# A change to a kernel

A Trainium2 kernel in raw Bass. Each change is traced through the code before it is run; then its result is given, and at the end why.

## The inputs

From the reference program:

~~~python
kernel_name = 'mk_prb_d2_jaxref_r4_43e25d'
~~~

The reference program's inputs, by name, type and shape:

~~~text
L0_attn_x: float32 [2, 2048, 256]
L0_attn_norm1_w: float32 [256]
L0_attn_W_in: float32 [256, 1064]
L0_attn_conv_w: float32 [544, 3]
L0_attn_conv_b: float32 [544]
L0_attn_dt_bias: float32 [8]
L0_attn_A_log: float32 [8]
L0_attn_D: float32 [8]
L0_attn_norm_gate_w: float32 [512]
L0_attn_W_out: float32 [512, 256]
L0_attn_norm2_w: float32 [256]
L0_attn_mlp_w1: float32 [256, 1024]
L0_attn_mlp_b1: float32 [1024]
L0_attn_mlp_w2: float32 [1024, 256]
L0_attn_mlp_b2: float32 [256]
L0_ffn_Wq: float32 [256, 256]
L0_ffn_routers: float32 [255, 256]
L0_ffn_leaf_keys: float32 [256, 256]
L0_ffn_leaf_values: float32 [256, 256]
L0_ffn_Wout_w: float32 [256, 256]
L0_ffn_Wout_b: float32 [256]
L1_attn_in_proj_w: float32 [1156, 256]
L1_attn_conv_w: float32 [640, 1, 4]
L1_attn_conv_b: float32 [640]
L1_attn_dt_bias: float32 [4]
L1_attn_A_log: float32 [4]
L1_attn_D_param: float32 [4]
L1_attn_norm_w: float32 [512]
L1_attn_out_proj_w: float32 [256, 512]
L1_ffn_Wr: float32 [256, 8]
L1_ffn_W1: float32 [8, 256, 1024]
L1_ffn_b1: float32 [8, 1024]
L1_ffn_W2: float32 [8, 1024, 256]
L1_ffn_b2: float32 [8, 256]
~~~

## The kernel

This version passes the check below. Parts that the changes do not touch are left out, as marked.

~~~python
import concourse.bass as bass
from concourse import mybir
from contextlib import ExitStack
P = 128
D = 256
KD = D // P
DI = 512
T = 512
CH = 4
NB, SEQ = 2, 2048
NT = NB * SEQ
STEPS = NT // T
TILES = NT // P
# ... lines 14 to 19 left out
BUNCH = 16
NH1 = 4
NR = NE + NH1
# ... lines 23 to 37 left out
    def __init__(self, sem, per, base=0):
        self.sem, self.per, self.base = sem, per, base
    def wait_ge(self, eng, step, n):
        value = step * self.per + n
        if isinstance(value, int) and value <= 0:
            return
        eng.wait_ge(self.sem, value + self.base if self.base else value)
def counted(signal, per):
    return Signal(signal.sem, per, signal.base + STEPS * signal.per)
class Chain:
    def __init__(self, sem, per, base=0):
# ... lines 49 to 56 left out
    def put(self, ins):
        self.n += 1
        ins.then_inc(self.links.sem, 1)
# ... lines 60 to 63 left out
class Layer:
    def __init__(self, name, taps, state, heads, cpart, tree):
        self.name, self.taps, self.state, self.heads, self.cpart = name, taps, state, heads, cpart
        self.hp = DI // heads
# ... lines 68 to 75 left out
        for c in range(CH):
            if c + 1 < CH:
                order += [f"z{c+1}", f"xt{c+1}"]
            order += [f"inter{c}", f"state{c}"]
# ... lines 80 to 87 left out
def program(nc, d, out):
    ctx = ExitStack()
    with ctx:
        def sb(name, shape, dt=fp32):
            return ctx.enter_context(nc.sbuf_tensor(name, shape, dt))
# ... lines 93 to 99 left out
        def sig(name, per=1):
            return Signal(sem(name), per)
        SC = sb("SC", [P, TILES, NE])
# ... lines 103 to 108 left out
        W = []
# ... lines 110 to 129 left out
        W0BIG = sb("m0big", [P, 3, KD * DI])
# ... lines 131 to 143 left out
        hits = sb("hits", [P, TILES, NE], bf16)
# ... lines 145 to 149 left out
        w1h0 = sb("w1h0", [P, HID], fp32r)
        xb = sb("xb", [P, CH, D])
        xo = sb("xo", [P, CH, D])
        nT = sb("nT", [P, KD, T])
        xp = sb("xp", [P, CH, D])
        h = sb("h", [P, CH, D])
        h2Tl = sb("h2Tl", [P, KD, T], fp32r)
        w1h2 = sb("w1h2", [P, HID // 2], fp32r)
        lT = sb("lT", [P, KD, T])
        routing_pad = sb("routing_pad", [P, D])
        dts = sb("dts", [P, 8, CH * 8])
        ex = sb("ex", [P, 3, CH * 8])
        dtv = sb("dtv", [P, 3, CH * 8])
        mv = sb("mv", [P, CH, 2])
        st6 = sb("st6", [P, CH, 6])
        ve = sb("ve", [P, 2 * CH])
        rs = sb("rs", [P, 2 * CH])
        gs = sb("gs", [P, 2, CH])
        xn = sb("xn", [P, CH, D])
        xin = sb("xin", [P, CH, D])
        hT = sb("hT", [P, KD, T])
        xbuf = sb("xbuf", [P, 5, T + 4])
        u = sb("u", [P, 5, T])
# ... lines 173 to 179 stand in the diff
        E = sb("E", [P, 2, 8 * P])
        Xsb = sb("Xsb", [P, 2, DI])
        Xdt = sb("Xdt", [P, 2, DI])
        Xs = sb("Xs", [P, 2, DI])
        XD = sb("XD", [P, 2, DI])
        Bs = sb("Bs", [P, 2, 64])
        yb = sb("yb", [P, 2, DI])
        junk = sb("junk", [P, DI], bf16)
        ssq = sb("ssq", [P, 2 * CH])
        ry = sb("ry", [P, 2 * CH])
        yT = sb("yT", [P, CH, P])
        lp = sb("lp", [P, 2, CH, LEAVES // 2])
        leaf = sb("leaf", [P, CH, LEAVES])
        h2Th = under("h2Th", [P, KD, T], fp32r)
        h2T = sb("h2T", [P, KD, T])
        w1h3 = under("w1h3", [P, T], fp32r, skip=T)
        tt = sb("tt", [P, 2, T])
        am = sb("am", [P, HB, T])
        UB, CB = (u, am[:, 0:5, :]), (Ct, am[0:64, 5, :])
        lp1 = lp[:, :, :, :].rearrange("p a c n -> p (a c n)")
        EX = lp1[:, 0:384].rearrange("p (j n) -> p j n", j=3)
        DT, WEND, ADT, DA = (lp1[:, 384 + P * k:384 + P * (k + 1)] for k in range(4))
        leaf1 = leaf[:, :, :].rearrange("p c n -> p (c n)")
        SCT, G8, Q8 = leaf1[:, 0:256], leaf1[:, 256:384], leaf1[:, 384:392]
        dAT = E[:, 0, 512:512 + P]
        id4 = tt[:, 0, :]
# ... lines 206 to 211 stand in the diff
        wq, wrT, lvT, woT = (am[:, k, :].rearrange("p (k n) -> p k n", k=KD) for k in range(4))
        nst = sb("nst", [P, 6])
        nmv = sb("nmv", [P, CH, 2])
        nve = sb("nve", [P, CH])
        nrs = sb("nrs", [P, CH])
        sm = sb("sm", [P, 3, CH])
        sx = sb("sx", [P, 2, CH, NE])
        mamba_room.close()
        ctx = outer
        IDX = sb("IDX", [P, NE * 8], u32)
        xg = sb("xg", [P, 2, 4, ROW])
        GE = sb("GE", [P, 2, NE, TILES])
        incl = sb("incl", [P, 2, NE, TILES])
        posx = sb("posx", [P, 2, NE, TILES])
        reset = sb("reset", [P, 2, NE, TILES])
        sel = sb("sel", [P, NE, TILES])
        hif = sb("hif", [P, NE, TILES])
        lof = sb("lof", [P, NE, TILES])
        need = sb("need", [P, NE])
        iotaf = sb("iotaf", [P, P])
        iotab = sb("iotab", [P, P], bf16)
        pidx = sb("pidx", [P, 1])
        tidx = sb("tidx", [P, TILES])
        oh8 = sb("oh8", [P, TILES, 8], bf16)
        OHR = sb("OHR", [P, TILES, 16], bf16)
        OL = sb("OL", [P, 2, BUNCH, P], bf16)
# ... lines 238 to 255 left out
        bank = [ctx.enter_context(nc.psum_tensor(f"bank{k}", [P, 512], fp32)) for k in range(8)]
# ... lines 257 to 269 left out
        dA_d = nc.dram_tensor("dA_d", [2 * STEPS, 2 * NH1 * P], fp32).ap()
# ... lines 271 to 281 left out
        prepped = sem("prepped")
# ... lines 283 to 295 left out
        for L in LAYERS[0:1]:
# ... lines 297 to 317 left out
            s.xc = sig(n + "conv_silu", 6)
# ... lines 319 to 325 left out
            s.S = sig(n + "state_ready", CH + 1)
            s.y0 = sig(n + "y_sum_ready", CH)
            s.yg = sig(n + "y_gated", CH)
            s.ssq = sig(n + "y_squares", CH)
            s.ry = sig(n + "y_rms", CH)
            s.yT = sig(n + "yT_ready", CH)
            s.x2 = sig(n + "mixed", CH)
            sets.append(s)
        s0, s1, n = sets[0], Signals(), "m1_"
        s1.f_full = [sig(n + f"front_full{k}", len(LAYERS[1].front) // 2) for k in range(2)]
        s1.head_full = [sem(n + f"head_full{k}") for k in range(2)]
        s1.hT_loaded = [sig(n + f"hT_loaded{q}", 8) for q in range(2)]
        s1.x_loaded = [sig(n + f"x_loaded{q}", 8) for q in range(2)]
        s1.dA_stored, s1.thr_stored, s1.thr_loaded = (sig(n + name, 16) for name in (
            "decays_stored", "threshold_stored", "threshold_loaded"))
        s1.dA_loaded = [sig(n + f"decays_loaded{half}", 16) for half in range(2)]
        s1.e_in, s1.e_out, s1.a, s1.cum_full, s1.ex, s1.w_end, s1.dA, s1.dAT_full = (counted(x, 1) for x in (
            s0.e_in, s0.e_out, s0.a, s0.cum_full, s0.ex, s0.w_end, s0.r, s0.v))
        s1.sct_full, s1.sct, s1.thr = (sig(n + name) for name in (
            "scoresT_full", "scoresT_ready", "threshold_ready"))
        s1.dAT = counted(s0.hT, 2)
        s1.xb, s1.halo, s1.u, s1.xc = (counted(x, per) for x, per in ((s0.xb, 10), (s0.halo, 5), (s0.u, 5), (s0.xc, 6)))
        s1.yo_full = counted(s0.yo_full, 2 * CH)
        (s1.zs, s1.xsb, s1.xdt, s1.xs, s1.g_full, s1.bs, s1.t1, s1.intra_full, s1.y0, s1.yg, s1.ssq, s1.ry,
         s1.yT, s1.x2, s1.S) = (counted(x, CH) for x in (
            s0.zs, s0.xsb, s0.xdt, s0.xs, s0.g_full, s0.bs, s0.t1, s0.intra_full, s0.y0, s0.yg, s0.ssq, s0.ry,
            s0.yT, s0.x2, s0.S))
        s1.E, s1.M, s1.rv = (sig(n + name, CH) for name in ("decays", "mask_ready", "y_var"))
        mv_sig = sig("var_ready")
        rs_sig = sig("rstd_ready")
        xn_sig = sig("xn_ready", CH)
        h_sig = sig("h_ready", CH)
        gs_sig = sig("gate_scale_ready", 2)
        tg_sig = sig("gate_tanh", CH)
        leaf_sig = sig("leaves_ready")
        lT_sig = sig("leavesT_ready", 2)
        b_full = [sig(f"back_full{k}", len(LAYERS[0].back) // 2) for k in range(2)]
        sq2 = sig("x2_squares", CH)
        r2_sig = sig("x2_rms")
        h2_sig = sig("h2_ready", CH)
        h2T_sig = sig("h2T_ready", 2)
        h2Tl_sig = sig("h2T_low_ready", 2)
        xb_sig = sig("residual_ready", CH)
        am_sig = sig("up_silu", HB)
        x1_sig = sig("x1_ready", CH)
        rt_sig = sig("router_read", 2)
        nve_sig = sig("next_var", CH)
        nrs_sig = sig("next_rstd", CH)
        xo_sig = sig("next_xn", CH)
        nT_sig = sig("next_xnT", 2)
        smx_sig = sig("router_shifted")
        dtr_sig = sig("next_dt_kept")
        sme_sig = sig("router_exp")
# ... lines 379 to 427 left out
        def front1(eng, kind, n):
            first = 1 if n == 0 else 2 * n
            later = 2 * n + (3 if n + 1 < TILES1 else 2)
            k, count = {"z": (0, first), "xt": (1, first), "inter": (0, later), "state": (1, later)}[kind]
            s1.f_full[k].wait_ge(eng, 0, count if n >= 0 else 0)
            return bank[k]
        def front_reader(s, name):
# ... lines 435 to 437 left out
            return {"dt": (s.v, 1), "gate": (tg_sig, 2 * n + 2),
                    "bc": (s.xb, 2), "x": (s.xb, 2 * (n + 2)), "z": (s.zs, n + 1), "xt": (s.xsb, n + 1),
                    "inter": (s.t1, n + 1), "state": (s.S, n + 2)}[kind]
# ... lines 441 to 459 left out
        def filled(ins, s, L, name):
            ins.then_inc(s.f_full[front_use(L, name)[0]].sem, 1)
        def back_filled(ins, name):
            ins.then_inc(b_full[back_use(name)[0]].sem, 1)
# ... lines 464 to 473 left out
        def _(sp):
            def load(dst, src, s, n=16):
                sp.dma_start(dst, src).then_inc(s, 16)
            def rows(name, n):
# ... lines 478 to 497 left out
            load(w["dtb"][:, :], rows("m0_dtb", LAYERS[0].heads), w_dt)
            load(w["A"][:, :], rows("m0_alog", LAYERS[0].heads), w_dt)
            square_load(w["x"][:, :, :], "m0_wx", w_x)
            load(w["conv"][:, :, :], d["m0_conv"], w_x)
            load(b2[:, 0, :], rows("b2", D), w_x)
            load(b2[:, 1, :], rows("treeb", D), w_x)
            square_load(w["z"][:, :, :], "m0_wz", w_late)
            load(w["D"][:, :], rows("m0_D", LAYERS[0].heads), w_late)
# ... lines 506 to 517 left out
            load(v["dtb"][:, :], rows("m1_dtb", LAYERS[1].heads), w_rest)
            load(v["A"][:, :], rows("m1_alog", LAYERS[1].heads), w_rest)
            load(v["D"][:, :], rows("m1_D", LAYERS[1].heads), w_rest)
# ... lines 521 to 590 left out
            def load_decays(i, half):
                s1.E.wait_ge(sp, i - 1, 2 * half + 2)
                sp.dma_start(dAB[half], dA_d[2 * i + half].partition_broadcast(P)).then_inc(s1.dA_loaded[half].sem, 16)
# ... lines 594 to 638 left out
        def _(pool):
# ... lines 640 to 659 left out
            def xrows(L, s, i, c):
# ... lines 661 to 663 left out
                if c >= 2:
                    front_wait(pool, L, s, i, f"state{c-2}")
                else:
                    front_wait(pool, L, s, i - 1, f"state{c+2}")
                x3 = Xsb[:, q, :].rearrange("p (h e) -> p h e", h=nh)
                g.tensor_tensor(Xs[:, q, :].rearrange("p (h e) -> p h e", h=nh), x3,
# ... lines 670 to 675 left out
            def y_rms(L, s, i, c, ch):
# ... lines 677 to 679 left out
                ch.put(g.tensor_scalar(ry[:, c:c + 1], ssq[:, c:c + 1], 1.0 / DI, 1e-5, ALU.mult, ALU.add))
# ... lines 681 to 689 left out
            def back_rms(b, ch):
                sq2.wait_ge(pool, b, CH)
                h2_sig.wait_ge(pool, b, 0)
                part = slice(CH, 2 * CH)
# ... lines 694 to 731 left out
            def step0(f, b, n):
                L, s = LAYERS[0], sets[0]
                if b is not None:
                    h2_sig.wait_ge(pool, b, CH)
                    if f is not None:
                        s.xc.wait_ge(pool, f, 6)
# ... lines 738 to 767 left out
            def xrows1(i, c):
                q, n = c % 2, CH * i + c
                hd = slice(NH1 * n, NH1 * (n + 1))
                s1.xsb.wait_ge(pool, i, c + 1)
                s1.w_end.wait_ge(pool, 0, 1)
                front1(pool, "state", n - 2)
                x3 = Xsb[:, q, :].rearrange("p (h e) -> p h e", h=NH1)
                g.tensor_tensor(Xs[:, q, :].rearrange("p (h e) -> p h e", h=NH1), x3,
                                WEND[:, hd].unsqueeze(2).to_broadcast([P, NH1, P]), ALU.mult).then_inc(s1.xs.sem, 1)
# ... lines 777 to 781 left out
            def y_rms1(i, c):
                s1.ssq.wait_ge(pool, i, c + 1)
                s1.x2.wait_ge(pool, i, c - 3)
                g.tensor_scalar(ry[:, c:c + 1], ssq[:, c:c + 1], 1.0 / DI, 1e-5, ALU.mult, ALU.add
# ... lines 786 to 792 left out
            g.iota(tidx[:, :], pattern=[[1, TILES]], base=0, channel_multiplier=0,
# ... lines 794 to 845 left out
        def _(act):
# ... lines 847 to 864 left out
            def conv_silu(L, s, i, j):
                blk = (j - 1) % 5
                s.u.wait_ge(act, i, j + 1)
                if j == 0:
                    n, cp = L.state, L.cpart
                    a.activation(s.Ct_buf[0:n, :], s.u_buf[cp:cp + n, 4, :], ACT.Silu).then_inc(s.xc.sem, 1)
                    a.activation(s.u_buf[0:n, 4, :], s.u_buf[0:n, 4, :], ACT.Silu).then_inc(s.xc.sem, 1)
                else:
                    a.activation(s.u_buf[:, blk, :], s.u_buf[:, blk, :], ACT.Silu).then_inc(s.xc.sem, 1)
# ... lines 874 to 893 left out
            def chunk(L, s, i, c):
# ... lines 895 to 897 left out
                a.activation(zs[:, q, :], p[:, :], ACT.Silu).then_inc(s.zs.sem, 1)
# ... lines 899 to 920 left out
            def up(b, k):
                p = back_wait(act, b, f"up{k}")
                back_wait(act, b - 1, "down3")
                a.activation(am[:, k, :], p[:, :], ACT.Silu, bias=b1[:, k:k + 1]).then_inc(am_sig.sem, 1)
# ... lines 925 to 996 left out
            with act.Fori(2, STEPS - 1) as i:
                step0(i, i - 1, i + 1)
            step0(STEPS - 1, STEPS - 2, None)
            step0(None, STEPS - 1, None)
            act.drain().then_inc(phase, 1)
            act.wait_ge(phase, 5)
            def raw1(i, j):
                blk, n = (j - 1) % 5, 5 * i + j
                p = bank[2 + n % 2]
                act.wait_ge(s1.head_full[n % 2], n // 2 + 1)
                if j == 0:
                    front1(act, "xt", CH * (i - 1) - 1)
                    front1(act, "inter", CH * (i - 1) - 1)
                    s1.g_full.wait_ge(act, i - 2, CH)
                ub, w = UB[i % 2], W[1]["conv"]
                a.activation(ub[:, blk, :], p[:, :], ACT.Identity, bias=w[:, blk, 4:5],
                             scale=w[:, blk, 3:4]).then_inc(s1.xb.sem, 1)
                s1.halo.wait_ge(act, i - 1, j + 1)
                a.activation(xbuf[:, blk, 3:3 + T], p[:, :], ACT.Copy).then_inc(s1.xb.sem, 1)
            def silu1(i, j):
                blk = (j - 1) % 5
                ub, cb = UB[i % 2], CB[i % 2]
# ... lines 1019 to 1025 stand in the diff
                q, n = c % 2, CH * i + c
                p = front1(act, "z", n)
                s1.yg.wait_ge(act, i, c - 1)
                a.activation(zs[:, q, :], p[:, :], ACT.Silu).then_inc(s1.zs.sem, 1)
                p = front1(act, "xt", n)
                s1.xs.wait_ge(act, i, c - 1)
                s1.y0.wait_ge(act, i, c - 1)
                a.activation(Xsb[:, q, :], p[:, :], ACT.Copy).then_inc(s1.xsb.sem, 1)
                s1.intra_full.wait_ge(act, i, c - 1)
                for k in range(NH1):
                    ins = a.activation(Xdt[:, q, P * k:P * (k + 1)], p[:, P * k:P * (k + 1)], ACT.Copy,
                                       scale=DT[:, NH1 * n + k:NH1 * n + k + 1])
                ins.then_inc(s1.xdt.sem, 1)
            def inter_read(i, c):
                q, n = c % 2, CH * i + c
                p = front1(act, "inter", n)
                s1.yo_full.wait_ge(act, i, 2 * (c - 2) + 1)
                s1.ssq.wait_ge(act, i, c - 1)
                for k in range(NH1):
                    ins = a.activation(yb[:, q, P * k:P * (k + 1)], p[:, P * k:P * (k + 1)], ACT.Copy,
                                       scale=EX[:, 0, NH1 * n + k:NH1 * n + k + 1])
                ins.then_inc(s1.t1.sem, 1)
            def square1(i, c):
# ... lines 1049 to 1055 left out
            def high_w1(e, m):
                w1_loaded.wait_ge(act, e, 16)
                up_full.wait_ge(act, 2 * e - 1, 2 * m + 2)
                sl = slice(2 * m * P, 2 * (m + 1) * P)
                a.activation(w1h[:, :, sl], ws1[:, :, sl], ACT.Copy).then_inc(w1_high.sem, 1)
            def high_w2(e, m):
                w2_loaded.wait_ge(act, e, 16)
                down_full.wait_ge(act, 2 * e - 1, 2 * m + 2)
                sl = slice(2 * m, 2 * (m + 1))
                a.activation(w2h[:, sl, :], ws2[:, sl, :], ACT.Copy).then_inc(w2_high.sem, 1)
# ... lines 1066 to 1077 left out
            a.activation(EX, SEG[:, 0:3 * P].rearrange("p (j n) -> p j n", j=3), ACT.Exp).then_inc(s1.ex.sem, 1)
# ... lines 1079 to 1153 left out
        def _(dve):
            v = nc.vector
            count = 0
            def scale(out_, factor):
                nonlocal count
                v.tensor_scalar(out_, out_, factor, None, ALU.mult, ALU.bypass).then_inc(prepped, 1)
# ... lines 1160 to 1163 left out
            v.memset(S[:, :], 0.0).then_inc(prepped, 1)
            v.memset(Ct[:, :], 0.0).then_inc(prepped, 1)
            v.memset(xbuf[:, :, 0:4], 0.0).then_inc(prepped, 1)
            v.memset(Bs[:, :, :], 0.0).then_inc(prepped, 1)
# ... lines 1168 to 1182 left out
            def fused_weights():
# ... lines 1184 to 1186 left out
                for k in range(KD):
                    v.tensor_copy(wg[:, k, :], BACK[k][:, 0:LEAVES]).then_inc(prepped, 1)
                    v.tensor_tensor(wv[:, k, :], BACK[k][:, LEAVES:2 * LEAVES], b2[:, 0, :], ALU.add).then_inc(prepped, 1)
                    count += 2
                assert count == PREPPED_FUSED, count
                dve.wait_ge(prepped, PREPPED_FUSED)
                v.tensor_copy(ID0.rearrange("p (h t) -> p h t", h=4),
                              ident[:, :].unsqueeze(1).to_broadcast([P, 4, P])).then_inc(own, 1)
            def late_weights():
# ... lines 1196 to 1200 left out
                dve.wait_ge(prepped, PREPPED_FIRST)
            def rest_of_weights():
                nonlocal count
                dve.wait_ge(w_rest, 16 * W_REST)
                for k in range(KD):
                    for a in range(2):
                        v.tensor_scalar(W1H[k][a], w1[:, k, a * HID // 2:(a + 1) * HID // 2], n2w[:, k:k + 1], None,
                                        ALU.mult, ALU.bypass).then_inc(prepped, 1)
                        count += 1
                dve.wait_ge(prepped, count)
                for k in range(KD):
                    for a in range(2):
                        v.scalar_tensor_tensor(out=W1L[k][a], in0=w1[:, k, a * HID // 2:(a + 1) * HID // 2],
                                               scalar=n2w[:, k:k + 1], in1=W1H[k][a], op0=ALU.mult,
                                               op1=ALU.subtract).then_inc(prepped, 1)
# ... lines 1216 to 1249 left out
            def conv(L, s, i, j, ch):
# ... lines 1251 to 1253 left out
                for k in range(L.taps - 1):
                    if k:
                        ch.see(dve)
                    ins = v.scalar_tensor_tensor(out=s.u_buf[:, blk, :], in0=xbuf[:, blk, k:k + T],
                                                 scalar=w[:, blk, k:k + 1], in1=s.u_buf[:, blk, :], op0=ALU.mult,
                                                 op1=ALU.add)
                    if k < L.taps - 2:
                        ch.put(ins)
                    else:
                        ins.then_inc(s.u.sem, 1)
# ... lines 1264 to 1276 left out
            def softplus(L, s, i, ch):
                n, w = CH * L.heads, W[LAYERS.index(L)]
                x, _, ratio, square, series, positive, log_decay = (dts[:, k, 0:n] for k in range(7))
                def op(ins):
                    ch.put(ins)
                    ch.see(dve)
# ... lines 1283 to 1298 left out
            def start(L, s, i):
# ... lines 1300 to 1304 left out
                s.S.wait_ge(dve, i, 0)
                v.tensor_scalar(S[:, :], S[:, :], flags[0:64, bass.ds(i, 1)], None,
                                ALU.mult).then_inc(s.S.sem, 1)
# ... lines 1308 to 1331 left out
            def chunk(L, s, i, c, ch):
                q, nh, hp = c % 2, L.heads, L.hp
                s.g_full.wait_ge(dve, i, c + 1)
                if c >= 2:
                    front_wait(dve, L, s, i, f"state{c-2}")
                else:
                    front_wait(dve, L, s, i - 1, f"state{c+2}")
                v.tensor_copy(Bs[:, q, 0:L.state], BTP0[q][:, 0:L.state]).then_inc(s.bs.sem, 1)
# ... lines 1340 to 1353 left out
            def sums(L, s, i, c, ch):
                q, nh, hp, n = c % 2, L.heads, L.hp, 64
                ex3 = s.ex_buf[:, :, c * nh:(c + 1) * nh]
                p = front_wait(dve, L, s, i, f"inter{c}")
# ... lines 1358 to 1367 left out
                s.S.wait_ge(dve, i, c + 1)
                s3 = S[:, :].rearrange("p (h e) -> p h e", h=nh)
# ... lines 1370 to 1376 left out
                p = front_wait(dve, L, s, i, f"state{c}")
                v.tensor_tensor(S[:, :], S[:, :], p[0:n, :], ALU.add).then_inc(s.S.sem, 1)
# ... lines 1379 to 1492 left out
                    v.tensor_tensor(SC[:, bass.ts(b, CH), :], sx[:, 1, :, :],
                                    sm[:, 2, :].unsqueeze(2).to_broadcast([P, CH, NE]),
                                    ALU.mult).then_inc(sc_sig.sem, 1)
                    dveb.end()
            v.memset(dAT0[:, 0:1], 0.0).then_inc(own, 1)
            norm(0)
            dt_weights()
            layer_norm(LAYERS[0], sets[0], 0, x_weights)
            fused_weights()
            late_weights()
            dve.wait_ge(own, 2)
            dt_raw(LAYERS[0], sets[0], 0)
            dt_steps(LAYERS[0], sets[0], 0)
            step0(1, 0, None)
            step0(2, 1, 0)
            with dve.Fori(2, STEPS - 1) as i:
                step0(i + 1, i, i - 1)
            step0(None, STEPS - 1, STEPS - 2)
            rest_of_mixer()
            step0(None, None, STEPS - 1)
            dve.drain().then_inc(phase, 1)
            dve.wait_ge(phase, 5)
            dve1.begin(0)
# ... lines 1516 to 1522 stand in the diff
                v.memset(bits[:, j:j + 1], j + 1).then_inc(prepped, 1)
                v.memset(bitsf[:, j:j + 1], float(j + 1)).then_inc(prepped, 1)
            v.memset(dAT[:, 0:1], 0.0).then_inc(s1.dAT.sem, 1)
            v.tensor_copy(b2s[:, :, :].rearrange("p q n -> p (q n)").rearrange("p (a n) -> p a n", n=64),
                          ident[0:64, 64:P].unsqueeze(1).to_broadcast([64, 8, 64])).then_inc(bias_steps.sem, 1)
            x, e, ratio, square, series, positive, log_decay = L1T
            dtr_sig.wait_ge(dve, STEPS, 0)
            op(v.tensor_tensor(x.rearrange("p (t h) -> p t h", h=NH1), RT[:, :, :],
                               W[1]["dtb"][:, :].unsqueeze(1).to_broadcast([P, TILES, NH1]), ALU.add))
            v.scalar_tensor_tensor(out=e, in0=x, scalar=-1.0, in1=x, op0=ALU.mult, op1=ALU.min
                                   ).then_inc(s1.e_in.sem, 1)
            v.tensor_copy(id4.rearrange("p (h t) -> p h t", h=NH1),
                          ident[:, :].unsqueeze(1).to_broadcast([P, NH1, P])).then_inc(prepped, 1)
            op(v.tensor_reduce(Q8, ident[:, :].rearrange("p (a b) -> p b a", b=NE), AXX, ALU.add))
            v.tensor_copy(G8.rearrange("p (a b) -> p a b", b=NE),
                          Q8.unsqueeze(1).to_broadcast([P, P // NE, NE])).then_inc(prepped, 1)
            s1.e_out.wait_ge(dve, 0, 1)
            op(v.tensor_scalar(square, e, 2.0, None, ALU.add))
            op(v.reciprocal(series, square))
            op(v.tensor_tensor(ratio, e, series, ALU.mult))
            op(v.tensor_tensor(square, ratio, ratio, ALU.mult))
            op(v.tensor_scalar(series, square, 1.0 / 17, None, ALU.mult))
# ... lines 1545 to 1550 left out
            op(v.tensor_tensor(log_decay.rearrange("p (t h) -> p t h", h=NH1), DT.rearrange("p (t h) -> p t h", h=NH1),
                               W[1]["A"][:, :].unsqueeze(1).to_broadcast([P, TILES, NH1]), ALU.mult))
# ... lines 1553 to 1556 left out
            dve.wait_ge(prepped, PREPPED + 11)
            def count(n):
# ... lines 1559 to 1565 left out
                for j in range(3):
                    ins = v.tensor_scalar(hits1, SCT, cand[:, j:j + 1].bitcast(fp32), 0.0, ALU.is_ge, ALU.add,
                                          accum_out=cnt[:, j:j + 1])
                    if j < 2:
                        op(ins)
                    else:
                        ins.then_inc(cnt_sig.sem, 1)
            def threshold(n):
# ... lines 1574 to 1580 left out
                else:
                    op(v.tensor_scalar(okm[:, 0:3], CNT, float(CAP), -1.0, ALU.is_ge, ALU.mult))
                    for j, bit in enumerate((1, 3, 1)):
                        ins = v.scalar_tensor_tensor(out=thr1[:, :], in0=okm[:, j:j + 1], scalar=bit << (28 - 2 * n),
                                                     in1=thr1[:, :], op0=ALU.bitwise_and, op1=ALU.bitwise_xor)
                        if n == 14 and j == 2:
                            ins.then_inc(s1.thr.sem, 1)
                        else:
                            op(ins)
                if n < 14:
                    count(n + 1)
            def above():
                s1.thr_loaded.wait_ge(dve, 0, 16)
                sc = SC[:, :, :].rearrange("p t e -> p e t")
                thrb = thr[:, :].bitcast(fp32).unsqueeze(2).to_broadcast([P, NE, TILES])
# ... lines 1596 to 1608 left out
            def ranks():
                dve.wait_ge(pre_read, 1)
                op(v.tensor_tensor(posx[:, :, :, :], posx[:, :, :, :], GE[:, :, :, :], ALU.subtract))
                op(v.tensor_scalar(need[:, :], incl[:, 0, :, TILES - 1], -1.0, float(CAP), ALU.mult, ALU.add))
                needb = need[:, :].unsqueeze(2).to_broadcast([P, NE, TILES])
# ... lines 1614 to 1627 left out
            def high_onehots(e):
                idx_full.wait_ge(dve, e, 0)
                op(v.tensor_tensor(oh8[:, :, :], hif[:, e, :].unsqueeze(2).to_broadcast([P, TILES, 8]),
                                   iotaf[:, 0:8].unsqueeze(1).to_broadcast([P, TILES, 8]), ALU.is_equal))
                op(v.tensor_scalar(OHR[:, :, 0:8], oh8[:, :, :], pidx[:, 0:1], None, ALU.mult))
                op(v.tensor_tensor(OHR[:, :, 8:16], oh8[:, :, :], tidx[:, :].unsqueeze(2).to_broadcast([P, TILES, 8]),
                                   ALU.mult))
            def onehot(e, k):
                if k == 0:
                    dve.wait_ge(iotas, 6)
                ins = v.tensor_scalar(OL[:, k // BUNCH, k % BUNCH, :], iotab[:, :], lof[:, e, k:k + 1], None,
                                      ALU.is_equal)
                if k % BUNCH == BUNCH - 1:
                    ins.then_inc(ol_ready.sem, 1)
# ... lines 1642 to 1646 left out
            def conv1(i, j):
                blk, ub, w = (j - 1) % 5, UB[i % 2], W[1]["conv"]
                s1.xb.wait_ge(dve, i, 2 * (j + 1))
                for k in range(3):
                    ins = v.scalar_tensor_tensor(out=ub[:, blk, :], in0=xbuf[:, blk, k:k + T],
                                                 scalar=w[:, blk, k:k + 1], in1=ub[:, blk, :], op0=ALU.mult,
                                                 op1=ALU.add)
                    if k < 2:
                        op(ins)
                    else:
                        ins.then_inc(s1.u.sem, 1)
# ... lines 1658 to 1662 left out
            def chunk1(i, c):
                q, n, half = c % 2, CH * i + c, c // 2
                s1.g_full.wait_ge(dve, i, c + 1)
                if c != 1 and i < 5:
                    threshold(3 * i + c - (c > 0))
                front1(dve, "state", n - 2)
                v.tensor_copy(Bs[:, q, :], BTP[:, 0:64]).then_inc(s1.bs.sem, 1)
                s1.dA_loaded[half].wait_ge(dve, i, 16)
                s1.intra_full.wait_ge(dve, i, c - 1)
                v.tensor_tensor_scan(E[:, q, 0:512], dAB[half][:, 512 * q:512 * (q + 1)], id4, 0.0, ALU.mult,
                                     ALU.add).then_inc(s1.E.sem, 1)
                s1.E.wait_ge(dve, i, c + 1)
                e3 = E[:, q, 0:512].rearrange("p (h t) -> p h t", h=NH1)
                v.tensor_tensor(e3, e3, GP.unsqueeze(1).to_broadcast([P, NH1, P]), ALU.mult).then_inc(s1.M.sem, 1)
            def sums1(i, c):
                q, n = c % 2, CH * i + c
                s1.t1.wait_ge(dve, i, c + 1)
                for k in range(NH1):
                    sl = slice(P * k, P * (k + 1))
                    ins = v.scalar_tensor_tensor(out=yb[:, q, sl], in0=Xsb[:, q, sl], scalar=W[1]["D"][:, k:k + 1],
                                                 in1=yb[:, q, sl], op0=ALU.mult, op1=ALU.add)
                op(ins)
                s1.intra_full.wait_ge(dve, i, c + 1)
                v.tensor_tensor(yb[:, q, :], yb[:, q, :], INTRA[:, :], ALU.add).then_inc(s1.y0.sem, 1)
                if n + 1 == CH * STEPS:
                    return
# ... lines 1689 to 1701 stand in the diff
                s1.ry.wait_ge(dve, i, c + 1)
                out_stored[c].wait_ge(dve, i - 1, 16)
                s1.x_loaded[i % 2].wait_ge(dve, i, 16 - 8 * (i % 2))
                v.scalar_tensor_tensor(out=x2[:, c, :], in0=YO2[c % 2][:, 0:D], scalar=ry[:, c:c + 1],
                                       in1=(xin, xn)[i % 2][:, c, :],
                                       op0=ALU.mult, op1=ALU.add).then_inc(s1.x2.sem, 1)
            def low_tokens(u):
                for k in range(KD):
                    xt_high.wait_ge(dve, u, k + 1)
                    v.tensor_tensor(xTl[:, k, :], bank[k][:, :], xTh[:, k, :],
                                    ALU.subtract).then_inc(xt_low.sem, 1)
            def low_w1(e, m):
                w1_high.wait_ge(dve, e, m + 1)
                sl = slice(2 * m * P, 2 * (m + 1) * P)
                v.tensor_tensor(w1l[:, :, sl], ws1[:, :, sl], w1h[:, :, sl], ALU.subtract).then_inc(w1_low.sem, 1)
            def low_w2(e, m):
                w2_high.wait_ge(dve, e, m + 1)
                sl = slice(2 * m, 2 * (m + 1))
                v.tensor_tensor(w2l[:, sl, :], ws2[:, sl, :], w2h[:, sl, :], ALU.subtract).then_inc(w2_low.sem, 1)
# ... lines 1721 to 1726 stand in the diff
            chunk1(0, 0)
            for n in range(TILES1):
                i, c = divmod(n, CH)
                following = i + 1 < STEPS
                if n + 1 < TILES1:
                    chunk1(*divmod(n + 1, CH))
                sums1(i, c)
                if following and c < 2:
                    conv1(i + 1, 3 * c)
                    conv1(i + 1, 3 * c + 1)
                if n:
                    mixed1(*divmod(n - 1, CH))
                if following and c == 0:
                    conv1(i + 1, 2)
                if n == 7:
                    bias_steps.wait_ge(dve, 0, 3)
                    v.tensor_tensor(b2s[32:32 + NE, :, :], b2f[:, :].unsqueeze(1).to_broadcast([NE, 2, D]),
                                    b2s[0:NE, :, :], ALU.subtract).then_inc(bias_steps.sem, 1)
                elif n == 22:
                    above()
                elif n == 23:
                    prefixes()
                elif n == 24:
# ... lines 1750 to 1755 left out
                elif n in (27, 28):
                    for k in range(TILES // 2):
                        onehot(0, TILES // 2 * (n - 27) + k)
# ... lines 1759 to 1814 left out
        def _(pe):
            t = nc.tensor
            def mm(out_, lhsT, rhs, first=True, last=True):
                return t.matmul(out_, lhsT, rhs, start=first, stop=last)
            pe.wait_ge(w_fuse, 16 * W_FUSE)
            for k in range(KD):
                sl = slice(k * P, (k + 1) * P)
                for j in range(KD):
                    mm(BACK[k][:, 0:LEAVES], wq[:, j, sl], wrT[:, j, :], j == 0, j == KD - 1)
                for j in range(KD):
                    last = mm(BACK[k][:, LEAVES:2 * LEAVES], lvT[:, j, sl], woT[:, j, :], j == 0, j == KD - 1)
            last.then_inc(fused_full, 1)
            pe.wait_ge(consts, 9 + NB + 1)
            def cols(c):
                return slice(c * P, (c + 1) * P)
            def dt_proj(L, s, i):
                w, n = W[LAYERS.index(L)], L.heads
                p = open_front(pe, L, s, i, "dt")
                for c in range(CH):
                    for k in range(KD):
                        last = mm(p[:, c * n:(c + 1) * n], s.hT_buf[:, k, cols(c)], w["dt"][:, k, :], k == 0,
                                  k == 1)
                filled(last, s, L, "dt")
            def in_proj(L, s, i, j):
                w, name = W[LAYERS.index(L)], L.blocks[j]
                p = open_front(pe, L, s, i, name)
                for k in range(KD):
                    lhsT = w["bc"][:, k, :] if j == 0 else w["x"][:, k, cols(j - 1)]
                    last = mm(p[:, :], lhsT, s.hT_buf[:, k, :], k == 0, k == 1)
                filled(last, s, L, name)
            def decay_log_sums(L, s, i):
# ... lines 1846 to 1848 left out
                for j, mat in enumerate((triU, strL, ones)):
                    mm(CUM[:, 32 * j:32 * j + m], mat[:, :], s.dtv_buf[:, 1, 0:m])
# ... lines 1851 to 1855 left out
            def rows_turned(L, s, i):
                for k in range(KD):
                    p = open_front(pe, L, s, i, f"hT{k}")
                    for c in range(CH):
                        if k == 0:
                            h_sig.wait_ge(pe, i, c + 1)
                        last = t.transpose(p[:, cols(c)], h[:, c, cols(k)], ident[:, :])
                    filled(last, s, L, f"hT{k}")
            def gates(L, s, i):
                for g in range(2):
                    p = open_front(pe, L, s, i, f"gate{g}")
                    for c in range(2):
                        for k in range(KD):
                            last = mm(p[:, c * LEAVES:(c + 1) * LEAVES], s.hT_buf[:, k, cols(2 * g + c)],
                                      wg[:, k, :], k == 0, k == 1)
                    filled(last, s, L, f"gate{g}")
            def chunk(L, s, i, c):
# ... lines 1873 to 1875 left out
                for k in range(KD):
                    last = mm(p[:, :], s.hT_buf[:, k, cols(c)], w["z"][:, k, :], k == 0, k == 1)
                filled(last, s, L, f"z{c}")
                if c == 0:
                    s.xc.wait_ge(pe, i, 6)
                p = open_front(pe, L, s, i, f"xt{c}")
                for k in range(CH):
                    last = t.transpose(p[:, cols(k)], s.u_buf[:, k, cols(c)], ident[:, :])
                filled(last, s, L, f"xt{c}")
                n = L.state
# ... lines 1886 to 1889 left out
                mm(GP0[q], s.u_buf[0:n, 4, cols(c)], s.Ct_buf[0:n, cols(c)])
                t.transpose(BTP0[q][:, 0:n], s.u_buf[0:n, 4, cols(c)], ident[0:n, 0:n]).then_inc(s.g_full.sem, 1)
            def recur(L, s, i, c):
                q, hp = c % 2, L.hp
                p = open_front(pe, L, s, i, f"inter{c}")
                s.S.wait_ge(pe, i, c + 1)
                filled(mm(p[:, :], s.Ct_buf[:, cols(c)], S[:, :]), s, L, f"inter{c}")
                p = open_front(pe, L, s, i, f"state{c}")
                s.bs.wait_ge(pe, i, c + 1)
                s.xs.wait_ge(pe, i, c + 1)
                filled(mm(p[0:64, :], Bs[:, q, :], Xs[:, q, :]), s, L, f"state{c}")
                s.y0.wait_ge(pe, i, c)
                s.xdt.wait_ge(pe, i, c + 1)
                for j in range(L.heads):
                    if j % 4 == 0:
                        s.M.wait_ge(pe, i, c * L.segs + j // 4 + 1)
                    last = mm(INTRA[:, j * hp:(j + 1) * hp], E0[c][:, j * P:(j + 1) * P],
                              Xdt[:, q, j * hp:(j + 1) * hp])
                last.then_inc(s.intra_full.sem, 1)
            def y_turned(L, s, i, c):
                s.yg.wait_ge(pe, i, c + 1)
                s.x2.wait_ge(pe, i, c)
                for k in range(CH):
                    last = t.transpose(YO[:, cols(k)], yb[:, c % 2, cols(k)], ident[:, :])
                last.then_inc(s.yo_full.sem, 1)
            def project(L, s, i, c):
                w = W[LAYERS.index(L)]
                s.yT.wait_ge(pe, i, c + 1)
                for k in range(CH):
                    last = mm(YO[:, 0:D], yT[:, k, :], w["out"][:, k, :], k == 0, k == CH - 1)
                last.then_inc(s.yo_full.sem, 1)
            def up(b, j):
# ... lines 1922 to 1924 left out
                for k in range(KD):
                    high, low = W1H[k][a][:, cols(n)], W1L[k][a][:, cols(n)]
                    mm(p[:, :], high, h2Th[:, k, :], k == 0, False)
                    mm(p[:, :], high, h2Tl[:, k, :], False, False)
                    last = mm(p[:, :], low, h2Th[:, k, :], False, k == KD - 1)
                back_filled(last, f"up{j}")
            def turned(b, name, src, ready, rows):
                ready.wait_ge(pe, b, rows)
                for k in range(KD):
                    p = open_back(pe, b, f"{name}{k}")
                    for c in range(CH):
                        last = t.transpose(p[:, cols(c)], src[:, c, cols(k)], ident[:, :])
                    back_filled(last, f"{name}{k}")
            def down(b, c, first, last):
                p = open_back(pe, b, f"down{c}") if first == 0 else BACK[back_use(f"down{c}")[0]]
                parts = [(lT, wv, k) for k in range(KD)] + [(am, w2, k) for k in range(HB)]
                for n in range(first, last):
                    x, w, k = parts[n]
                    ins = mm(p[:, 0:D], x[:, k, cols(c)], w[:, k, :], n == 0, n == len(parts) - 1)
                if last == len(parts):
                    back_filled(ins, f"down{c}")
            def step0(f, b, n):
# ... lines 1947 to 1956 left out
                if b is not None:
                    if isinstance(b, int) and b == 0:
                        pe.wait_ge(prepped, PREPPED_UP)
# ... lines 1960 to 1997 left out
                if b is not None:
                    for g in range(2):
                        p = open_back(pe, b, f"nT{g}")
                        xo_sig.wait_ge(pe, b, 2 * g + 2)
                        for k in range(KD):
                            for c in range(2):
                                last = t.transpose(p[:, (2 * k + c) * P:(2 * k + c + 1) * P],
                                                   xo[:, 2 * g + c, cols(k)], ident[:, :])
# ... lines 2006 to 2008 left out
                if b is not None:
                    for g in range(2):
                        p = open_back(pe, b, f"rt{g}")
                        nT_sig.wait_ge(pe, b, g + 1)
                        for c in range(2):
                            for k in range(KD):
                                last = mm(p[:, c * NR:(c + 1) * NR], nT[:, k, cols(2 * g + c)], wr[:, k, :],
# ... lines 2016 to 2018 left out
            pe.wait_ge(prepped, PREPPED_DT)
            dt_of(LAYERS[0], sets[0], 0)
            in_proj(LAYERS[0], sets[0], 0, 0)
            pe.wait_ge(prepped, PREPPED_X)
            in_proj(LAYERS[0], sets[0], 0, 1)
            pe.wait_ge(prepped, PREPPED_FIRST)
# ... lines 2025 to 2032 left out
            def in_proj1(i, j):
# ... lines 2034 to 2041 left out
                for k in range(KD):
                    lhsT = w["bc"][:, k, :] if j == 0 else w["x"][:, k, cols(j - 1)]
                    last = mm(p[:, :], lhsT, (hT, h2T)[i % 2][:, k, :], k == 0, k == 1)
                last.then_inc(s1.head_full[n % 2], 1)
            def open1(kind, n):
                if kind in ("z", "xt") and n >= 2:
                    (s1.t1, s1.S)[kind == "xt"].wait_ge(pe, 0, n - 1)
                elif kind in ("z", "xt"):
                    (s1.zs, s1.xdt)[kind == "xt"].wait_ge(pe, 0, n)
                else:
                    (s1.zs, s1.xdt)[kind == "state"].wait_ge(pe, 0, min(n + 2, TILES1))
                    if n + 1 == TILES1:
                        (s1.t1, s1.S)[kind == "state"].wait_ge(pe, 0, n)
                return bank[0 if kind in ("z", "inter") else 1]
            def filled1(ins, kind):
                ins.then_inc(s1.f_full[0 if kind in ("z", "inter") else 1].sem, 1)
            def chunk1(i, c):
                ub, cb, n = UB[i % 2], CB[i % 2], CH * i + c
                p = open1("z", n)
                for k in range(KD):
                    last = mm(p[:, :], (hT, h2T)[i % 2][:, k, cols(c)], W[1]["z"][:, k, :], k == 0, k == 1)
                filled1(last, "z")
                if c == 0:
                    s1.xc.wait_ge(pe, i, 6)
                p = open1("xt", n)
                for k in range(CH):
                    last = t.transpose(p[:, cols(k)], ub[:, k, cols(c)], ident[:, :])
                filled1(last, "xt")
                s1.bs.wait_ge(pe, i, c)
                s1.M.wait_ge(pe, i, c)
                if c != 1 and i < 5:
                    cnt_sig.wait_ge(pe, 3 * i + c - (c > 0), 1)
                    mm(CNT, G8, cnt[:, 0:3])
# ... lines 2075 to 2088 stand in the diff
                s1.xdt.wait_ge(pe, i, c + 1)
                s1.M.wait_ge(pe, i, c + 1)
                for k in range(NH1):
                    last = mm(INTRA[:, cols(k)], E[:, q, cols(k)], Xdt[:, q, cols(k)])
                last.then_inc(s1.intra_full.sem, 1)
            def y_turned1(i, c):
                s1.yg.wait_ge(pe, i, c + 1)
                s1.x2.wait_ge(pe, i, c - 1)
                for k in range(CH):
                    last = t.transpose(YO2[c % 2][:, cols(k)], yb[:, c % 2, cols(k)], ident[:, :])
                last.then_inc(s1.yo_full.sem, 1)
            def project1(i, c):
                s1.yT.wait_ge(pe, i, c + 1)
                for k in range(CH):
                    last = mm(YO2[c % 2][:, 0:D], yT[:, k, :], W[1]["out"][:, k, :], k == 0, k == CH - 1)
                last.then_inc(s1.yo_full.sem, 1)
            def slots(e, b):
                ol_ready.wait_ge(pe, 2 * e + b, 1)
                for k in range(BUNCH * b, BUNCH * (b + 1)):
                    last = mm(SLOTS[min(e, 1)], OL[:, b, k % BUNCH, :], OHR[:, k, :], k == 0, k == TILES - 1)
                if b:
                    last.then_inc(idx_full.sem, 1)
            sc_sig.wait_ge(pe, STEPS, 0)
            for k in range(2):
                last = t.transpose(YO[:, cols(k)], SC[:, 16 * k:16 * (k + 1), :].rearrange("p t e -> p (t e)"),
# ... lines 2114 to 2118 left out
            for j, mat in enumerate((triU, strL, ones)):
                last = mm(SEG[:, cols(j)], mat[:, :], ADT)
# ... lines 2121 to 2126 left out
            for n in range(TILES1):
# ... lines 2128 to 2142 left out
                if n == 23:
# ... lines 2144 to 2146 left out
                    mm(bank[2][:, :], triU[:, :], ge).then_inc(pre_full, 1)
                    mm(bank[3][:, :], ones[:, :], ge).then_inc(pre_full, 1)
# ... lines 2149 to 2153 left out
            def tokens(u):
                gathered[u % 2].wait_ge(pe, u // 2, 64)
                for k in range(KD):
                    gelu_sig.wait_ge(pe, u - 1, HB - 1 + k)
                    for c in range(4):
                        last = t.transpose(bank[k][:, cols(c)], xg[:, u % 2, c, cols(k)], ident[:, :])
# ... lines 2160 to 2166 left out
            def up(u, j):
# ... lines 2168 to 2174 left out
                for k in range(KD):
                    for n, (w, x) in enumerate(parts((w1h, xTh), (w1l, xTl))):
                        last = mm(bank[j % 2][:, :], w[:, k, cols(j)], x[:, k, :],
                                  k == 0 and n == 0, k == KD - 1 and n == 2)
                last.then_inc(up_full.sem, 1)
            def down(u, k):
                e = u // 2
                if k == 0:
                    bias_steps.wait_ge(pe, 0, 4)
                    ye_sig.wait_ge(pe, u - 1, 4)
                    for half in range(2):
                        mm(bank[2 + half][:, :], b2sel[:, e, :], b2s[:, :, :].rearrange("p q n -> p (q n)"),
# ... lines 2187 to 2190 left out
                for c in range(4):
                    for n, (x, w) in enumerate(parts((amh, w2h), (aml, w2l))):
                        last = mm(bank[2 + c // 2][:, (c % 2) * D:(c % 2 + 1) * D], x[:, k % 4, cols(c)],
# ... lines 2194 to 2209 left out
def kernel(**inputs):
# ... lines 2211 to 2215 left out
    def spread(a, rows, width):
        o = np.zeros((width,) + a.shape[1:], a.dtype)
        for at, lo, hi in rows:
# ... lines 2219 to 2225 left out
    cb = {"m0": arr("L0_attn_conv_b"), "m1": arr("L1_attn_conv_b")}
    for L, pre in zip(LAYERS, ("L0_attn_", "L1_attn_")):
        n, w = L.name, win[L.name]
        s, at = L.state, 2 * DI
        place = [(0, 0, s), (L.cpart, s, 2 * s)]
        h[n + "_wz"] = w[:, 0:DI]
        h[n + "_wx"] = w[:, DI:at]
        h[n + "_wbc"] = spread(w[:, at:at + 2 * s].T, place, P).T
        h[n + "_wdt"] = w[:, at + 2 * s:]
        taps = np.concatenate([cw[n], cb[n][:, None]], axis=1)
        taps = np.concatenate([taps[0:DI], spread(taps[DI:], place, P)], axis=0)
# ... lines 2237 to 2263 left out
~~~

## The check

Each version is built for the chip and then run in the instruction-level simulator with its race detector on. The run must end, and the outputs must be finite and agree with the reference within bounds. A version can fail by a data race, a semaphore race, a deadlock, NaN or inf, wrong values, a read of memory that it has not written, or a refusal by the build. The simulator fills memory that was never written with NaN and refuses most reads of bytes that still belong to an earlier tile.

## Change 1, to the kernel above

~~~diff
--- before.py
+++ after.py
@@ -173,7 +173,8 @@
         Ct = sb("Ct", [64, T])
         RT = sb("RT", [P, TILES, NH1])
         rtb = sb("rtb", [P, CH, NR])
-        S = sb("S", [64, DI])
+        SS = sb("S", [P, DI])
+        S, S1 = SS[0:64, :], SS[:, 0:2 * P]
         zs = sb("zs", [P, 2, DI])
         dA0b = sb("dA0b", [P, 8 * P])
         dAT0 = sb("dAT0", [CH * 8, P])
@@ -206,6 +207,7 @@
         dAB = [W0BIG[:, half, :] for half in range(2)]
         hits1 = hits[:, :, :].rearrange("p t e -> p (t e)")
         L1T = [dA0b[:, P * k:P * (k + 1)] for k in range(7)]
+        EXS = dA0b[:, 7 * P:7 * P + 2 * TILES]
         E0 = tuple((dA0b[:, :], E[:, 0, :], E[:, 1, :])[c % 3] for c in range(CH))
         W1H = ((w1h0[:, 0:HID // 2], w1h0[:, HID // 2:]), (w1h2[:, :], w1h3[:, :]))
         W1L = tuple(tuple(w1l0[:, k, a * HID // 2:(a + 1) * HID // 2] for a in range(2)) for k in range(KD))
@@ -1019,7 +1021,8 @@
                 s1.u.wait_ge(act, i, j + 1)
                 if j == 0:
                     a.activation(cb[0:64, :], ub[64:P, 4, :], ACT.Silu).then_inc(s1.xc.sem, 1)
-                    a.activation(ub[0:64, 4, :], ub[0:64, 4, :], ACT.Silu).then_inc(s1.xc.sem, 1)
+                    s1.xc.wait_ge(act, i, 1)
+                    a.activation(ub[:, 4, :], ub[:, 4, :], ACT.Silu).then_inc(s1.xc.sem, 1)
                 else:
                     a.activation(ub[:, blk, :], ub[:, blk, :], ACT.Silu).then_inc(s1.xc.sem, 1)
             def chunk1(i, c):
@@ -1516,7 +1519,7 @@
             def op(ins):
                 dve1.put(ins)
                 dve1.see(dve)
-            v.memset(S[:, :], 0.0).then_inc(prepped, 1)
+            v.memset(SS[:, :], 0.0).then_inc(prepped, 1)
             v.memset(xbuf[:, :, 0:4], 0.0).then_inc(prepped, 1)
             v.memset(thrf[:, :], 0.0).then_inc(prepped, 1)
             for j in range(3):
@@ -1689,13 +1692,13 @@
                 p = front1(dve, "state", n)
                 s1.S.wait_ge(dve, i, c)
                 if (n + 1) % (CH * STEPS // NB) == 0:
-                    v.memset(S[:, :], 0.0).then_inc(s1.S.sem, 1)
+                    v.memset(S1, 0.0).then_inc(s1.S.sem, 1)
                     return
-                for k in range(NH1):
+                for k in range(NH1 // 2):
                     sl = slice(P * k, P * (k + 1))
-                    ins = v.scalar_tensor_tensor(out=S[:, sl], in0=S[:, sl],
-                                                 scalar=EX[0:64, 2, NH1 * n + k:NH1 * n + k + 1],
-                                                 in1=p[0:64, sl], op0=ALU.mult, op1=ALU.add)
+                    ins = v.scalar_tensor_tensor(out=S1[:, sl], in0=S1[:, sl],
+                                                 scalar=EXS[:, 2 * n + k:2 * n + k + 1],
+                                                 in1=p[:, sl], op0=ALU.mult, op1=ALU.add)
                 ins.then_inc(s1.S.sem, 1)
             def mixed1(i, c):
                 s1.yo_full.wait_ge(dve, i, 2 * c + 2)
@@ -1721,6 +1724,10 @@
             conv1(0, 0)
             s1.ex.wait_ge(dve, 0, 1)
             v.tensor_tensor(WEND, DT, EX[:, 1, :], ALU.mult).then_inc(s1.w_end.sem, 1)
+            for half in range(2):
+                rows = slice(64 * half, 64 * (half + 1))
+                op(v.tensor_copy(EXS[rows, :].rearrange("p (t k) -> p t k", k=2),
+                                 EX[rows, 2, :].rearrange("p (t h) -> p t h", h=NH1)[:, :, 2 * half:2 * half + 2]))
             for j in range(1, 5):
                 conv1(0, j)
             count(0)
@@ -2075,14 +2082,16 @@
                 mm(GP, ub[0:64, 4, cols(c)], cb[0:64, cols(c)])
                 t.transpose(BTP[:, 0:64], ub[0:64, 4, cols(c)], ident[0:64, 0:64]).then_inc(s1.g_full.sem, 1)
             def recur1(i, c):
-                cb, n = CB[i % 2], CH * i + c
+                ub, cb, n = UB[i % 2], CB[i % 2], CH * i + c
                 s1.bs.wait_ge(pe, i, c + 1)
                 s1.S.wait_ge(pe, i, c)
                 p = open1("inter", n)
-                filled1(mm(p[:, :], cb[:, cols(c)], S[:, :]), "inter")
+                mm(p[:, 0:2 * P], cb[0:64, cols(c)], S1[0:64, :])
+                filled1(mm(p[:, 2 * P:4 * P], ub[64:P, 4, cols(c)], S1[64:P, :]), "inter")
                 s1.xs.wait_ge(pe, i, c + 1)
                 p = open1("state", n)
-                filled1(mm(p[0:64, :], Bs[:, c % 2, :], Xs[:, c % 2, :]), "state")
+                mm(p[0:64, 0:2 * P], Bs[:, c % 2, :], Xs[:, c % 2, 0:2 * P])
+                filled1(mm(p[64:P, 0:2 * P], Bs[:, c % 2, :], Xs[:, c % 2, 2 * P:4 * P]), "state")
             def intra1(i, c):
                 q = c % 2
                 s1.y0.wait_ge(pe, i, c)
~~~

### Trace

1. The hunks, in order.
 - Allocation: `S` [64, DI] becomes `SS` [P, DI], with views `S = SS[0:64, :]` and `S1 = SS[:, 0:2 * P]`.
 - `EXS = dA0b[:, 7 * P:7 * P + 2 * TILES]`: a new name on columns 896 to 959 of `dA0b`.
 - `silu1`, j == 0: an ACT self-wait on `s1.xc`, then Silu on all 128 partitions of `ub[:, 4, :]`.
 - DVE start of phase two: the memset covers `SS`.
 - `sums1`: two updates on [128, 128] of `S1` from bank 1, scalar `EXS`; the reset becomes `S1`.
 - DVE setup: two copies `EX` to `EXS`, each through `op`.
 - PE `recur1`: "inter" (bank 0) and "state" (bank 1) become two matmuls each.

2. Allocation. A [64, 512] fp32 tensor reserves 2 KiB on every partition, as does [128, 512], so addresses do not move. Layer 0 uses `S[:, :]` and `S[:, :].rearrange(...)`, which an access pattern of 64 partitions still serves. Do partitions 64 to 127 have a first writer? `v.memset(SS[:, :], 0.0).then_inc(prepped, 1)` fills them, with the same increment count, and DVE passes `dve.wait_ge(prepped, PREPPED + 11)` before its first `sums1`. The old memset stood in the same place.

3. `EXS`. `L1T` takes blocks 0 to 6, columns 0 to 895; TILES = 4096/128 = 32, so `EXS` is 896 to 959, inside 1024. The printed layer 1 names on `dA0b` are only these; `E0` is read in layer 0, which ends before `dve.wait_ge(phase, 5)`. Whether lines 238 to 255 place a later buffer there that is filled early is not visible.
 Shapes: `EXS[rows, :]` gives [64, 32, 2]; `EX[rows, 2, :]` gives [64, 128], then [64, 32, 4], sliced to [64, 32, 2]. For half = 1 both operands start at partition 64. Is row 2 of `EX` valid on partitions 64 to 127? `for j, mat in enumerate((triU, strL, ones))` makes j = 2 the all-ones product, so every partition holds the same total, and the Exp covers [P, 3, 128]. Copies follow `s1.ex.wait_ge(dve, 0, 1)`, and `op` waits for each one before `sums1` reads `EXS` as a scalar. Whether the chain class checks a fixed number of puts lies in left-out lines.

4. `silu1`. At i = 0 the first Silu reads `ub[64:P, 4, :]`, writes `cb` and brings `xc` to base + 1. `s1.xc.wait_ge(act, i, 1)` asks for base + 6i + 1; only ACT increments that semaphore, six per step, so at i = 3 the count before is base + 18 and the wait is for 19. It cannot block and no other increment can stand in. It orders the in-place write behind the read of raw C. Six increments per step remain, so `s1.xc.wait_ge(pe, i, 6)` still holds. After it `ub[64:P, 4, :]` holds Silu(C), the same values as `cb`.

5. Reuse of `ub`. PE now reads `ub[64:P, 4, cols(c)]` in `recur1`, later than the old last read for `GP`. Could `raw1(i, 0)` overwrite it? It waits `front1(act, "inter", CH * (i - 1) - 1)`. For i = 2 that is n = 3, the last chunk of step 0, with count 2*3 + 3 = 9 on `f_full[0]`. The order z0, z1, inter0, z2, inter1, z3, inter2, z4, inter3 puts inter3 ninth. `filled1` hangs on the second matmul, the one reading `ub`, so this wait covers the new read.

6. State. `mm(p[0:64, 0:2 * P], Bs..., Xs[..., 0:2 * P])` and `filled1(mm(p[64:P, 0:2 * P], ..., Xs[..., 2 * P:4 * P]), "state")`: K = 128, M = 64, output starts 0 and 64. These are two column tiles. Both carry `start=True`; the clearing reaches only the quadrants written, 0 and 1, then 2 and 3, so neither harms the other. The Trainium skill's PSUM page allows different column tiles to write one bank at the same time on disjoint partitions. The single increment is on the later matmul, and matmuls complete in order.
 DVE then reads `p[:, sl]` for columns 0 to 255 on 128 partitions, all written. Head mapping: partition half h, block k holds head 2h + k; `EXS[:, 2 * n + k]` holds the decay of head 2h + k on that half. At n = 15 and n = 31, (n + 1) % 16 == 0; n = 15 clears `S1` whole, and n = 31 returns earlier. Operands: one PSUM tensor, one SBUF tensor, scalar and output all starting at partition 0, which is legal.

7. Ordering of `S1`. DVE overwrites it after `front1(dve, "state", n)`; the state matmul follows both inter matmuls on PE, and matmuls complete in program order. PE reads after `s1.S.wait_ge(pe, i, c)`. Both directions are held.

8. Inter. The lines are
 `mm(p[:, 0:2 * P], cb[0:64, cols(c)], S1[0:64, :])` and
 `filled1(mm(p[:, 2 * P:4 * P], ub[64:P, 4, cols(c)], S1[64:P, :]), "inter")`.
 Values: columns 0 to 255 are heads 0 and 1, 256 to 511 heads 2 and 3, which agrees with `inter_read`. Operands of the second both start at partition 64, K = 64, a legal tile position. Its `start=True` clears bits and not data, and the first matmul is already a whole group, so no sum is lost.
 Where do the two sit in the array? The row tile follows the operands' start partition: the first takes rows 0 to 63, the second rows 64 to 127. Both have M = 128, so both write all four quadrants, and both write bank 0. Does anything separate them? They are adjacent on the PE queue, with no wait between; `s1.xs.wait_ge` comes after the second.

9. Does queue order close it? The Trainium skill's TensorE page says that matmuls on different row groups run concurrently, starting about 4 ns apart, with ordered starts and ends. Order of completion is not exclusion: 256 columns stream for over 100 ns. The PSUM page says that different row tiles cannot access one PSUM bank at the same time and that software must synchronise them; two writes from different row tiles into one bank and quadrant raised a collision at 4 or more fp32 columns. Here there are 256. Disjoint columns do not help, since the conflict is per bank and quadrant.
 Does the kernel already hold such a pair? The printed K = 64 products, `GP` and `BTP`, both read partitions 0 to 63, one row tile. So this pair is new, and it occurs on every trip: n = 0, n = 15, n = 31.

10. The other changed matmuls. The state pair reads 128 rows and writes bank 1, so the inter pair does not meet it in one bank. `open1("inter", n)` and the reader waits keep ACT out of bank 0 until `filled1` fires. Nothing further is left open there.

11. Weighing. Values, counts, reuse of `ub`, `EXS` and `S1` all close on printed lines, but for what step 3 leaves to lines left out. What remains is the inter pair: two unsynchronised TensorE writes from row tiles 0 and 64 into all quadrants of bank 0, from the first chunk on. It breaks a stated rule on every schedule. The doubt is whether the simulator's detector watches two matmuls of one queue; if it goes by queue order, the values are right and the version would pass. The forecast is a PSUM bank conflict at the first `recur1` of layer 1.

Verdict before the run: it fails with a data race (chance of passing: 45 in 100).

### Result

The version failed with a data race.

~~~text
PsumBankConflict: PSUM bank conflict (core 0): PE WRITE(bank0) and the earlier PE WRITE(bank0) both use PSUM bank 0, partitions 0-31, and nothing orders them: the earlier instruction is PE instruction #2138 and engine PE is only synchronized with PE instructions through #2131. PSUM collision: two Tensor Engine matmuls from different row tiles (stationary operands at SBUF partitions 0 and 64, tiling mode 64x128) write the same PSUM bank quadrant (partitions 0-127 and 0-127) without ordering. The PE array runs different row tiles of one tiling mode concurrently; on trn2 this is NRT error 1004 (PSUM_COLLISION) at 4 or more fp32 columns per matmul and silently wrong sums at 1-2 columns.
Prior Instruction I-10306 :  PE Matmult wait:S[m0_z_silu]>=34 out=[dt.float32@bank0_set:[[512, 128], [1, 256]]] in=[dt.float32@S_set:[[512, 64], [1, 256]], dt.float32@Ct_set:[[512, 64], [1, 128]]] start_tensor_calc=True stop_tensor_calc=True tile_size=(64, 128) tile_position=(0, 0) 
Current Instruction I-10307 :  PE Matmult out=[dt.float32@bank0_set+256:[[512, 128], [1, 256]]] in=[dt.float32@S_set+32768:[[512, 64], [1, 256]], dt.float32@u_set+165888:[[2560, 64], [1, 128]]] start_tensor_calc=True stop_tensor_calc=True tile_size=(64, 128) tile_position=(64, 0)  update:S[m1_front_full0]++1
~~~

## Trying a fix

Steps 8 and 9 found this: #2138 (I-10306, row tile 0) and I-10307 (row tile 64) are the two "inter" matmuls, both writing bank 0. A repair must make PE wait on the first one's completion; `s1.sct_full`, likely raised once by PE in setup, can count it.

~~~diff
--- before.py
+++ after.py
@@ -2087,5 +2087,6 @@
                 s1.S.wait_ge(pe, i, c)
                 p = open1("inter", n)
-                mm(p[:, 0:2 * P], cb[0:64, cols(c)], S1[0:64, :])
+                mm(p[:, 0:2 * P], cb[0:64, cols(c)], S1[0:64, :]).then_inc(s1.sct_full.sem, 1)
+                s1.sct_full.wait_ge(pe, n, 2)
                 filled1(mm(p[:, 2 * P:4 * P], ub[64:P, 4, cols(c)], S1[64:P, :]), "inter")
                 s1.xs.wait_ge(pe, i, c + 1)
~~~

With one setup increment, the first matmul of chunk n brings `s1.sct_full` to n + 2, which the new wait requires before the second matmul. Both run on PE, so the wait cannot close a cycle, and `f_full` counts stay. The main risk is the setup count, which lies in left-out lines: none would deadlock, two would leave the collision. `last` points to one increment. The changed state pair, not yet reached, may hide another fault. Chance of passing: 84 in 100.

The patched version passed the check.

The patch cures the fault: the second "inter" matmul now waits for the completion of the first, and the split stays whole. The forecast guessed at left-out lines for the setup count. The pass bears it out, as none would have deadlocked and two would have left the collision; the patched version was not run on a chip. The try says that a repair "must" make PE wait, which is too strict: halves on one row tile, or in different banks, would not make this pair either.

## Why change 1 failed

The deciding rule, from the PSUM page and the message alike, is that different row tiles of one tiling mode may not write one PSUM bank and quadrant at once, and software must order them.

Before the change the whole "inter" product was one matmul on one row tile, and the waits in `open1` kept it apart from other writes to that bank.

The hazard is real on trn2, where the PSUM page reports a collision error for two such writes.

The trace in hindsight. Steps 8 and 9 decided it: two row tiles, one bank, and queue order judged not to be exclusion.

One step is false in a detail that changes nothing. Step 9 says "The printed K = 64 products, `GP` and `BTP`". Layer 0's `mm(p[:, :], s.Ct_buf[:, cols(c)], S[:, :])` also contracts over 64 partitions. It starts at partition 0 too, as does the `b2sel` product over 64 partitions in `down`, so the pair is still the only printed one on two row tiles.

Step 11's doubt whether the detector watches two matmuls of one queue is settled: it does. Step 3 left later buffers on `dA0b` and the chain class to left-out lines; the patched version keeps `EXS` and the state split and passes.

To carry over. When two matmuls use different row tiles, as when one is split into two with operands starting at partitions 0 and 64, check whether both write the same PSUM bank and quadrant. If they do and share a tiling mode, look for a wait, direct or through another engine, or an explicit drain, that puts the second after the first one's completion, since queue order and disjoint columns do not separate such row tiles.
